# A change to a kernel

A Trainium2 kernel in raw Bass. Each change is traced through the code before it is run; then its result is given, and at the end why.

## The inputs

From the reference program:

~~~python
kernel_name = 'mk_metaformer_d2_conv_nchw128_13fca7'
~~~

The reference program's inputs, by name, type and shape:

~~~text
x: float32 [4, 128, 64, 64]
L0_conv_w_reduce: float32 [32, 128]
L0_conv_b_reduce: float32 [32]
L0_conv_w_span: float32 [392, 32]
L0_conv_b_span: float32 [392]
L0_ffn_sigma: float32 [16]
L0_ffn_phi: float32 [4096, 16]
L0_ffn_M_u: float32 [4, 3, 128, 128]
L0_ffn_M_phi_plus: float32 [4, 16, 128, 128]
L0_ffn_M_phi_minus: float32 [4, 16, 128, 128]
L0_ffn_log_weights: float32 [4]
L0_ffn_gumbel: float32 [4]
L1_conv_W_sp: float32 [16, 9]
L1_conv_b_sp: float32 [9]
L1_conv_W_o1: float32 [128, 8]
L1_conv_b_o1: float32 [8]
L1_conv_W_o2: float32 [8, 128]
L1_conv_b_o2: float32 [128]
L1_conv_W_i1: float32 [128, 8]
L1_conv_b_i1: float32 [8]
L1_conv_W_i2: float32 [8, 128]
L1_conv_b_i2: float32 [128]
L1_ffn_router_w: float32 [128, 8]
L1_ffn_router_b: float32 [8]
L1_ffn_expert_w: float32 [8, 128, 128]
L1_ffn_expert_b: float32 [8, 128]
~~~

## The kernel

This version passes the check below. Parts that the changes do not touch are left out, as marked.

~~~python
from contextlib import ExitStack
import numpy as np
import concourse.bass as bass
from concourse import mybir
F32 = mybir.dt.float32
BF16 = mybir.dt.bfloat16
ALU = mybir.AluOpType
ACT = mybir.ActivationFunctionType
AX = mybir.AxisListType
NB, C, H, W = 4, 128, 64, 64
T = H * W
P = 128
CH = 512
NCH = T // CH
NT = CH // P
# ... lines 16 to 18 left out
WP = W + 2 * PADW
RT = T // P
SLOTS = RT + KW - 1
NE = 8
# ... lines 23 to 29 stand in the diff
        self.nc, self.tag, self.ctx = nc, tag, ExitStack()
    def __enter__(self):
        return self
    def __exit__(self, *a):
        return self.ctx.__exit__(*a)
    def sb(self, name, shape, dt=F32):
        return self.ctx.enter_context(self.nc.sbuf_tensor(f"{self.tag}_{name}", shape, dt))
    def ps(self, name, shape, dt=F32):
        return self.ctx.enter_context(self.nc.psum_tensor(f"{self.tag}_{name}", shape, dt))
    def sem(self, name):
        return self.ctx.enter_context(self.nc.semaphore(f"{self.tag}_{name}"))
def split3(eng, src, tmp, hi, mid, lo, step):
    step(eng.tensor_copy(hi, src))
    step(eng.tensor_tensor(tmp, src, hi, ALU.subtract))
    step(eng.tensor_copy(mid, tmp))
    step(eng.tensor_tensor(lo, tmp, mid, ALU.subtract))
def prepare(nc, I, S):
    with Arena(nc, "prep") as A:
# ... lines 48 to 51 left out
        sg = A.sb("sg", [P, 3, KF])
# ... lines 53 to 58 left out
        mp = A.sb("mp", [P, 2, 2, KF * C])
        mu = A.sb("mu", [P, 2, 3, C])
        acc = A.sb("acc", [P, 2, KF * C])
        au = A.sb("au", [P, 3, C])
        ab = A.sb("ab", [P, KX * C])
        tmp = A.sb("tmp", [P, KX * C])
        parts = A.sb("parts", [P, 3, KX * C], BF16)
# ... lines 66 to 68 left out
        pw = A.ps("pw", [P, 512])
        pb = A.ps("pb", [1, 512])
        small_in = A.sem("small_in")
        mats_in = [A.sem(f"mats_in{k}") for k in range(2)]
# ... lines 73 to 79 left out
        parts_out = A.sem("parts_out")
# ... lines 81 to 84 left out
        def _(sp):
            sp.dma_start(lg[:, 0, :], I["lw"].partition_broadcast(P)).then_inc(small_in, 16)
            sp.dma_start(lg[:, 1, :], I["gum"].partition_broadcast(P)).then_inc(small_in, 16)
            sp.dma_start(sg[:, 0, :], I["sigma"].partition_broadcast(P)).then_inc(small_in, 16)
            sp.dma_start(wr[:], I["w_reduce"]).then_inc(small_in, 16)
            sp.dma_start(br[:], I["b_reduce"]).then_inc(small_in, 16)
            sp.dma_start(ws[:], I["w_span"]).then_inc(small_in, 16)
            sp.dma_start(bs[:], I["b_span"]).then_inc(small_in, 16)
            sp.dma_start(prio[:], I["prio"]).then_inc(small_in, 16)
            sp.dma_start(d2[:], I["d2"].rearrange("p (a b) -> p a b", a=16)).then_inc(small_in, 16)
# ... lines 95 to 105 stand in the diff
                for side in (0, WP - PADW):
                    sp.dma_start(S["XN"][b][:, side:side + PADW, :], zero[0:H, 0:PADW * C].rearrange(
                        "h (w c) -> h w c", c=C)).then_inc(out_done, 16)
                    n += 1
# ... lines 110 to 112 left out
            sp.dma_start(S["SP"][32], zero[:, 0:2 * KX]).then_inc(out_done, 16)
            sp.dma_start(S["VP"], zero[0:66, 0:NB * 66].rearrange("h (b w) -> h b w", b=NB)).then_inc(out_done, 16)
            sp.wait_ge(wc_ready, 3)
            sp.dma_start(S["WC"], wc[:]).then_inc(out_done, 16)
            sp.dma_start(S["KB"], kb[:]).then_inc(out_done, 16)
            sp.dma_start(S["D2M"], d2[:].rearrange("p a b -> p (a b)")).then_inc(out_done, 16)
            n += 5
# ... lines 120 to 127 stand in the diff
        def _(pe):
            pe.wait_ge(small_in, 16 * 9)
            pe.matmul(pw[:, 0:TAPS * NG], wr[:], ws[:], start=True, stop=True).then_inc(wprod, 1)
            pe.matmul(pb[:, 0:TAPS * NG], br[:], ws[:], start=True, stop=True).then_inc(wprod, 1)
# ... lines 132 to 139 left out
        def _(v):
# ... lines 141 to 149 left out
            v.tensor_tensor(kb[:], pb[:, 0:TAPS * NG], bs[:], ALU.add).then_inc(wc_ready, 1)
            step(v.tensor_tensor(sm[:, 2, :], lg[:, 0, :], lg[:, 1, :], ALU.add))
# ... lines 152 to 154 left out
            step(v.tensor_reduce(s1[:, 1:2], sm[:, 1, :], AX.X, ALU.add))
# ... lines 156 to 163 left out
            step(v.tensor_tensor(sm[:, 8, :], sm[:, 7, :], sm[:, 3, :], ALU.add))
            step(v.memset(mk[:], 0.0))
            for i in range(4):
                step(v.tensor_scalar(mk[:, 0:16 >> i], mk[:, 0:16 >> i], sm[:, 6, i:i + 1], None, ALU.add))
            v.tensor_tensor(d2[:], d2[:], mk[:].rearrange("p (a o) -> p a o", o=1).to_broadcast([P, 16, 4]),
                            ALU.mult).then_inc(wc_ready, 1)
            for i in range(4):
                v.wait_ge(mats_in[i % 2], 48 * (i // 2 + 1))
                wi = sm[:, 8, i:i + 1]
                for dst, src in ((acc, mp[:, i % 2]), (au, mu[:, i % 2])):
                    if i == 0:
                        last = v.tensor_scalar(dst[:], src, wi, None, ALU.mult)
                    else:
                        last = v.scalar_tensor_tensor(dst[:], src, wi, dst[:], ALU.mult, ALU.add)
                    step(last)
                v.sem_inc(mats_used, 1)
            sv = sg[:, 2, :].rearrange("p (k o) -> p k o", o=1).to_broadcast([P, KF, C])
            for x, (op, m) in enumerate(((ALU.add, 0), (ALU.subtract, 1))):
                step(v.tensor_tensor(tmp[:, 0:KF * C], acc[:, 0, :], acc[:, 1, :], op))
                step(v.tensor_tensor(ab[:, 0:KF * C].rearrange("p (k e) -> p k e", k=KF),
                                     tmp[:, 0:KF * C].rearrange("p (k e) -> p k e", k=KF), sv, ALU.mult))
                step(v.tensor_copy(ab[:, KF * C:KF * C + C], au[:, m, :]))
                step(v.tensor_copy(ab[:, KF * C + C:], au[:, 2, :]))
                if x:
                    v.wait_ge(parts_out, 48)
                split3(v, ab[:], tmp[:], parts[:, 0, :], parts[:, 1, :], parts[:, 2, :], step)
                v.sem_inc(parts_ready, 1)
def normalise_in(nc, I, S):
    NQ, D = NB * NCH, 4
    with Arena(nc, "lnc") as A:
# ... lines 194 to 260 left out
        def _(act):
# ... lines 262 to 267 left out
            with act.Fori(0, NQ // D) as i:
                for k in range(D):
                    act.wait_ge(x_turned, D * i + k + 1 + D)
                    act.wait_ge(outs[k], 64 * i + 64)
                    act.activation(xt[:, k], px[:, k].rearrange("p (t c) -> p t c", t=NT), ACT.Copy).then_inc(xt_ready, 1)
# ... lines 273 to 282 left out
                for k in range(D):
                    act.wait_ge(xn_turned, D * i + k + 1)
                    act.activation(xnc[:, k], pn[:, k], ACT.Copy).then_inc(xnc_ready, 1)
# ... lines 286 to 310 left out
SR = 4
HT = 25
def involution(nc, I, S):
# ... lines 314 to 323 left out
    with Arena(nc, "inv") as A:
# ... lines 325 to 348 left out
        def _(sp):
# ... lines 350 to 352 left out
            with sp.Fori(0, NQ // 4) as i:
                for c in range(4):
# ... lines 355 to 357 left out
                    for j in range(KW):
                        for r in range(2):
                            dst = X7[64 * r:64 * r + 64, j, bass.ds((i % 2) * (16 * C) + (3 + 4 * c) * C, CH)]
# ... lines 361 to 367 left out
        def _(pool):
# ... lines 369 to 373 left out
            with pool.Fori(0, NQ // 4) as i:
                for c in range(4):
                    q = 4 * i + c
                    for p, k in enumerate(pairs):
# ... lines 378 to 381 left out
                        pool.tensor_tensor(psm[:, p % SR, :], prod[:, slot(c, t0), :], prod[:, slot(c, t1), :],
                                           ALU.add).then_inc(pair_done, 1)
        @block.tensor
        def _(pe):
# ... lines 386 to 396 left out
            with pe.Fori(0, NQ // 4) as i:
                for c in range(4):
# ... lines 399 to 404 left out
                    for k, tt in enumerate(items):
# ... lines 406 to 409 left out
                        if len(tt) == 1:
                            pe.wait_ge(mul_done, M0 + TAPS * q + tt[0] + 1)
                            src = prod[:, slot(c, tt[0]), :]
                        else:
                            p = pairs.index(k)
                            pe.wait_ge(pair_done, NPAIR * q + NPAIR + p + 1)
                            src = psm[:, p % SR, :]
# ... lines 417 to 419 left out
        def _(act):
# ... lines 421 to 431 left out
            def load_xt(q, k):
                src = S["XT"].rearrange(tiles, p=P, t=NT)
                src = src[q] if isinstance(q, int) else src[bass.ds(q, 1)].rearrange("o p t c -> (o p) t c")
                act.dma_start(xt[:, k].rearrange("p (t c) -> p t c", t=NT), src).then_inc(xt_in[k], 16)
# ... lines 436 to 439 left out
            with act.Fori(0, NQ // 4) as i:
                for c in range(4):
# ... lines 442 to 447 left out
                    act.activation(cv[:, k], acc[:, k], ACT.Copy).then_inc(cv_ready, 1)
# ... lines 449 to 485 left out
def forward(nc, I, S):
    NU = NB * 2
    with Arena(nc, "fwd") as A:
# ... lines 489 to 502 left out
        pt = A.ps("pt", [P, 4, CH])
# ... lines 504 to 508 left out
        u_ready, turned, x1c_ready = A.sem("u_ready"), A.sem("turned"), A.sem("x1c_ready")
# ... lines 510 to 519 left out
        def _(sp):
            sp.dma_start(ident[:], I["ident"]).then_inc(const_in, 16)
            sp.dma_start(d1[:], I["d1"]).then_inc(const_in, 16)
            sp.dma_start(ph[:], I["phix"].rearrange("(q h p) k -> q h (p k)", q=P, h=16)).then_inc(const_in, 16)
            with sp.Fori(0, NU // 2) as i:
                for k in range(2):
                    sp.wait_ge(turned, 4 * (2 * i + k) + 4)
                    sp.sem_inc(passed, 1)
                    sp.wait_ge(u_ready, 2 * i + k + 1)
# ... lines 529 to 538 left out
        def _(v):
# ... lines 540 to 553 left out
            def body(n, k, more, i):
                if more:
                    v.wait_ge(u_ready, n + 2)
# ... lines 557 to 564 left out
            for n in range(2):
                v.wait_ge(f_done, 8 * NU + 2 * n + 2)
                v.tensor_copy(po[:, 1, 8 * n:8 * n + 8, :].rearrange("p h m -> p (h m)"),
                              pf[:, 2 * n + 1, 0:16 * KX]).then_inc(so_ready, 1)
        @block.scalar
        def _(act):
            act.sem_inc(turned, 8)
            act.sem_inc(x1c_ready, 4)
            act.sem_inc(u_ready, 2)
# ... lines 574 to 580 left out
            def normalise(n, k):
# ... lines 582 to 587 left out
                m.then_inc(u_ready, 1)
            def body(n, k, more, i):
                if k == 0:
                    act.wait_ge(c_out, 16 * i + 16)
                for c in range(4):
                    act.wait_ge(turned, 4 * n + c + 9)
                    dst = x1c[:, 0, :].rearrange("c (q m) -> c m q", q=P)[:, 16 * k + 4 * c:16 * k + 4 * c + 4]
                    act.activation(dst, pt[:, c, :].rearrange("c (m q) -> c m q", m=4),
                                   ACT.Copy).then_inc(x1c_ready, 1)
# ... lines 597 to 599 left out
                for c in range(4):
                    act.wait_ge(f_done, 8 * n + 2 * c + 1)
                    act.activation(so[:, 0, k, 2 * c:2 * c + 2, :].rearrange("p h m -> p (h m)"),
                                   pf[:, 2 * (c % 2), :], ACT.Copy).then_inc(so_a, 1)
                for half, ready in ((0, so_a), (1, so_ready)):
                    act.wait_ge(ready, 4 * n + 6)
                    dst = S["SF"][:, 16 * half:16 * half + 16].rearrange("b f (l y h) m -> b y (f l) (h m)", y=2, l=8)
                    dst = dst[i, k] if isinstance(i, int) else dst[bass.ds(i, 1), k].rearrange("o q m -> (o q) m")
                    act.dma_start(dst, so[:, half, k].rearrange("p h m -> p (h m)")).then_inc(
                        s_out[half][k], 16)
                if k == 1:
                    act.wait_ge(x1c_ready, 4 * n + 8)
                    dst = S["X1C"][i] if isinstance(i, int) else S["X1C"][bass.ds(i, 1)].rearrange("o c t -> (o c) t")
                    act.dma_start(dst, x1c[:, 0, :]).then_inc(c_out, 16)
            normalise(0, 0)
            units(act, body)
            for n in range(2):
                act.wait_ge(f_done, 8 * NU + 2 * n + 1)
                act.activation(po[:, 0, 8 * n:8 * n + 8, :].rearrange("p h m -> p (h m)"),
                               pf[:, 2 * n, 0:16 * KX], ACT.Copy).then_inc(so_a, 1)
# ... lines 620 to 629 left out
        def _(pe):
# ... lines 631 to 639 left out
            def body(n, k, more, i):
                pe.wait_ge(u_ready, n + 3)
# ... lines 642 to 657 left out
def filters(nc, I, S):
    with Arena(nc, "flt") as A:
        sp_ = A.sb("sp", [P, 2, 2, 2 * KX])
        fw = A.sb("fw", [P, 2, 2, 2, NF2])
        vv = A.sb("vv", [KX, 2, 2 * NF2])
        tmp = A.sb("tmp", [KX, 2, 2 * NF2])
        parts = A.sb("parts", [KX, 2, 3, 2, 2 * NF2], BF16)
        pv = A.ps("pv", [KX, 2, 2, 256])
        loads = [A.sem(f"loads{k}") for k in range(2)]
# ... lines 667 to 671 left out
        def _(sp):
            for f in range(NF1):
# ... lines 674 to 676 left out
                sp.dma_start(sp_[:, k, 0], spx[f]).then_inc(loads[k], 16)
                sp.dma_start(sp_[:, k, 1], spx[16 + f]).then_inc(loads[k], 16)
                sp.dma_start(fw[:, k], I["fw"][f].rearrange("b (p s f) -> b p s f", p=2, s=4)[:, :, 0:2]).then_inc(loads[k], 16)
        @block.tensor
        def _(pe):
            for f in range(NF1):
                k = f % 2
                pe.wait_ge(loads[k], 48 * (f // 2) + 48)
                if f >= 2:
                    pe.wait_ge(chain, 4 * (f - 1))
                for x in range(2):
                    for part in range(2):
                        m = pe.matmul(pv[:, k, x], sp_[:, k, part, x * KX:x * KX + KX],
                                      fw[:, k, part].rearrange("b s f -> b (s f)"), start=part == 0, stop=part == 1)
                m.then_inc(v_done, 1)
        @block.vector
        def _(v):
# ... lines 694 to 698 left out
            for f in range(NF1):
# ... lines 700 to 703 left out
                split3(v, pv[:, k], tmp[:], parts[:, k, 0], parts[:, k, 1], parts[:, k, 2], step)
                v.sem_inc(parts_ready, 1)
        @block.scalar
        def _(act):
            for f in range(NF1):
                k = f % 2
                act.wait_ge(parts_ready, f + 1)
                for s in range(3):
                    act.dma_start(S["VS"][s, f].rearrange("k x c f -> k x (c f)"), parts[:, k, s]).then_inc(outs[k], 16)
            for k in range(2):
# ... lines 714 to 731 stand in the diff
        in_v = [A.sem(f"in_v{k}") for k in range(2)]
        in_s = [A.sem(f"in_s{k}") for k in range(2)]
# ... lines 734 to 740 stand in the diff
                return ap[i]
            n = len(ap.shape)
            names = [f"x{k}" for k in range(n)]
            return ap[bass.ds(i, 1)].rearrange(f"{' '.join(names)} -> ({names[0]} {names[1]}) {' '.join(names[2:])}")
        @block.gpsimd
        def _(sp):
# ... lines 747 to 753 stand in the diff
                                 one(S["VS"][part], f).rearrange("k x c f -> k (x c f)")).then_inc(in_v[k], 16)
                sp.dma_start(F[:, k].rearrange("b p s f -> b (p s f)"), one(I["fw"], f)).then_inc(in_s[k], 16)
                for part in range(2):
                    src = S["SF"].rearrange("n f b m -> f b n m")
                    sp.dma_start(Ss[:, k, part], one(src, f + 16 * part)).then_inc(in_s[k], 16)
            load(0, 0)
            load(1, 1)
# ... lines 761 to 768 stand in the diff
                sp.wait_ge(in_s[k], 48 * (NF1 // 2 + 1))
        @block.tensor
        def _(pe):
            def second_step(f, k, unit):
# ... lines 773 to 901 stand in the diff
        F = A.sb("f", [P, 2, 3, P])
        to = A.sb("to", [P, 2, 2, 2 * CH])
        pt = A.ps("pt", [P, 2, 2, 2 * CH])
        loads = [A.sem(f"loads{k}") for k in range(2)]
# ... lines 906 to 908 left out
        def f_loop(eng, body):
            with eng.Fori(0, NF1 // 2) as i:
                for k in range(2):
                    body(2 * i + k, k, i)
            body(NF1 - 1, 0, NF1 // 2)
        def at(ap, f):
            return ap[f] if isinstance(f, int) else ap[bass.ds(f, 1)].rearrange("o p m -> (o p) m")
        @block.gpsimd
# ... lines 917 to 936 stand in the diff
        @block.scalar
        def _(act):
            act.sem_inc(tr, 2)
# ... lines 940 to 942 left out
            def body(f, k, i):
                act.wait_ge(t_out[k], 32 * i + 32)
                act.wait_ge(t_done, 2 * f + 5)
                act.activation(to[:, k, 0, :], pt[:, k, 0, :], ACT.Copy).then_inc(tr, 1)
            f_loop(act, body)
        @block.vector
        def _(v):
            def body(f, k, i):
                v.wait_ge(t_out[k], 32 * i + 32)
                v.wait_ge(t_done, 2 * f + 6)
                v.tensor_copy(to[:, k, 1, :], pt[:, k, 1, :]).then_inc(ti, 1)
            f_loop(v, body)
        @block.sync
        def _(sp):
            def body(f, k, i):
                for c, ready in ((0, tr), (1, ti)):
                    sp.wait_ge(ready, f + 3)
                    sp.dma_start(at(S["TD"], f + 16 * c), to[:, k, c, :]).then_inc(t_out[k], 16)
            f_loop(sp, body)
            for k in range(2):
                sp.wait_ge(t_out[k], 32 * (NF1 // 2 + 1 - k) + 32)
def tokens_back(nc, I, S, X):
    HB = 32
    D = 4
    with Arena(nc, "bck") as A:
        d2 = A.sb("d2", [P, 64])
        Tt = A.sb("t", [P, D, 2 * NB * C])
        px = A.ps("px", [P, 2, 8, 64])
        const_in = A.sem("const_in")
        loads = [A.sem(f"loads{k}") for k in range(D)]
# ... lines 973 to 980 left out
        def _(pool):
            src = S["TD"][0:32].rearrange("f (l h) m -> h (f l) m", l=4)
            with pool.Fori(0, HB // D) as i:
                for k in range(D):
                    pool.wait_ge(x_done, D * i + k + 1)
                    pool.dma_start(Tt[:, k], src[bass.ds(D * i + k, 1)].rearrange("o q m -> (o q) m")).then_inc(loads[k], 16)
        @block.tensor
        def _(pe):
            pe.sem_inc(x_done, D)
            pe.wait_ge(const_in, 32)
            with pe.Fori(0, HB // D) as i:
                for k in range(D):
                    pe.wait_ge(loads[k], 16 * i + 16)
# ... lines 994 to 998 left out
        def _(v):
            v.sem_inc(x_added, 2)
            v.wait_ge(const_in, 32)
            with v.Fori(0, HB // D) as i:
                for k in range(D):
# ... lines 1004 to 1006 left out
                    v.tensor_tensor(xs, px[:, k % 2].rearrange("c (x b) q -> c x b q", x=2), xs, ALU.add).then_inc(x_added, 1)
def ln_tensor(pe, onesm, src, pm, pvar, sq, s, n, credit=0, depth=2):
    for j in range(depth):
        pe.wait_ge(s["src"], depth * n + j + 1 + credit)
        pe.wait_ge(s["d"], depth * n + j + 1)
        pe.matmul(pm[:, j], onesm[:], src(j), start=True, stop=True).then_inc(s["mean"], 1)
# ... lines 1013 to 1016 left out
def ln_vector(v, src, pm, d, sd, out, s, n, depth=2):
    for j in range(depth):
        v.wait_ge(s["mean"], depth * n + j + 1)
        v.wait_ge(s["out"], depth * n + j + 1)
        v.tensor_tensor(d[:, j], src(j), pm[:, j], ALU.subtract).then_inc(s["d"], 1)
# ... lines 1022 to 1024 left out
def ln_scalar(act, d, sq, sd, pvar, eps, s, n, depth=2):
# ... lines 1026 to 1033 left out
    for j in range(depth):
        act.wait_ge(s["sd"], depth * n + j + 1 + depth)
        act.activation(sd[:, j], sd[:, j], ACT.Exp, scale=-0.5).then_inc(s["rs"], 1)
def ln_sems(A, tag):
    return {k: A.sem(f"{tag}_{k}") for k in ("src", "mean", "d", "sq", "var", "sd", "rs", "out")}
def second_norm(nc, I, X, XN, pool4):
    NQ, D = NB * NCH, 4
    with Arena(nc, "ln2") as A:
# ... lines 1042 to 1054 left out
        def _(pool):
            pool.memset(onesm[:], 1.0 / C).then_inc(set_up, 1)
            pool.memset(eps[:], EPS_C).then_inc(set_up, 1)
            pool.sem_inc(s["src"], NQ)
# ... lines 1059 to 1078 left out
def gates(nc, I, XN, pool4, cosp, ci):
    with Arena(nc, "gat") as A:
# ... lines 1081 to 1090 left out
        ps = A.ps("ps", [P, 512])
# ... lines 1092 to 1096 left out
        def _(sp):
            for dst, name in ((wsp, "W_sp"), (bsp, "b_sp"), (wo1, "W_o1"), (bo1, "b_o1"), (wo2, "W_o2"),
                              (wi1, "W_i1"), (bi1, "b_i1"), (wi2, "W_i2"), (bi2, "b_i2")):
                sp.dma_start(dst[:], I[name]).then_inc(w_in, 16)
# ... lines 1101 to 1127 left out
        def _(pe):
# ... lines 1129 to 1133 left out
            pe.matmul(ps[0:8, 16:16 + NB], wi1[:], gap[:], start=True, stop=True).then_inc(pe_done, 1)
# ... lines 1135 to 1140 left out
def image(nc, S, XN, ci):
    with Arena(nc, "img") as A:
# ... lines 1143 to 1155 left out
        def _(act):
            for q in range(NB * NCH):
# ... lines 1158 to 1160 left out
                act.activation(vr[:, q % 4], pv[:, q % 4], ACT.Copy).then_inc(vr_ready, 1)
# ... lines 1162 to 1170 left out
def experts(nc, I, S, X, cosp, out):
    GR = 2048
    NGR, GC, GT = NB * T // GR, GR // CH, GR // P
    NCHAIN = 20
    NM = NE - 2
    with Arena(nc, "moe") as A:
# ... lines 1177 to 1203 left out
        def _(sp):
            for dst, src in ((ident[:], I["ident"]), (ew[:], I["expert_w"]), (rw[:], I["router_w"]),
                             (rb[:], I["router_b"].partition_broadcast(P)), (prio[:], I["prio8"])):
                sp.dma_start(dst, src).then_inc(const_in, 16)
# ... lines 1208 to 1210 left out
            dst = out.rearrange("b c (h n m) -> b h n c m", h=2, n=GC)
# ... lines 1212 to 1219 left out
        def _(pool):
# ... lines 1221 to 1225 left out
            pool.sem_inc(s["src"], 1)
# ... lines 1227 to 1231 left out
            with pool.Fori(0, NGR) as i:
                pool.wait_ge(conv_done, GC * i + GC)
                for ti in range(3):
                    src = rows[bass.ds(i // 2, 1), bass.ds((i % 2) * 32 + ti, 32), :]
                    for tj in range(3):
                        pool.dma_start(v9[3 * ti + tj:3 * ti + tj + 1], src[:, :, tj:tj + W]).then_inc(v9_in, 16)
        @block.tensor
        def _(pe):
# ... lines 1240 to 1251 left out
            with pe.Fori(0, NGR) as i:
# ... lines 1253 to 1256 left out
                for h in range(GC // 2):
                    for j in range(2):
                        n = 2 * h + j
                        pe.wait_ge(s["src"], GC * i + n + 1)
# ... lines 1261 to 1283 left out
        def _(act):
# ... lines 1285 to 1287 left out
            with act.Fori(0, NGR) as i:
                act.wait_ge(conv_done, GC * i + GC)
                act.activation(cs[:], cosp[:, bass.ds(i // 2, 1), :].rearrange("p o c -> p (o c)"), ACT.Copy).then_inc(cs_ready, 1)
# ... lines 1291 to 1295 left out
                for t in range(GT):
                    act.wait_ge(lg_done, (GT + 1) * i + t + 2)
                    act.wait_ge(yt_used, GT * i + max(t, 2))
                    for k in range(2):
                        act.activation(yt[:, t % 3, k], ex[:, 2 * (t % 3) + k, 0:C], ACT.Identity,
                                       scale=gb[:, 7, t, 4 * k:4 * k + 1]).then_inc(begun, 1)
                    if t == 0:
                        act.wait_ge(gt_turned, i + 1)
                        act.activation(gt[:], pl[:, P:2 * P], ACT.Copy).then_inc(gt_ready, 1)
        @block.vector
        def _(v):
# ... lines 1307 to 1339 left out
            def finish_chunk(i, n):
                v.wait_ge(yt_used, GT * i + 4 * n + 4 + 2)
                v.wait_ge(outs[n % 2], 16 * (GC // 2 * i + n // 2) + 16)
                v.tensor_tensor(fin[:, n % 2], x3[:, n], pf[:], ALU.add).then_inc(fin_ready, 1)
            with v.Fori(0, NGR) as i:
                for h in range(GC // 2):
                    for n in (2 * h, 2 * h + 1):
                        v.wait_ge(conv_done, GC * i + n + 1 + GC)
                        v.tensor_tensor(x3[:, n], X[:, bass.ds(i * GR + n * CH, CH)], pf[:], ALU.add).then_inc(s["src"], 1)
                    v.wait_ge(s["src"], GC * i + 2 * h + 3)
                    ln_vector(v, lambda j: x3[:, 2 * h + j], pm, d, sd, lambda j: z[:, 2 * h + j], s, (GC // 2) * i + h)
                gate(i)
                for t in range(GT):
                    v.wait_ge(lg_done, (GT + 1) * i + t + 2)
                    for m in range(NM):
                        k, e = m % 2, m // 2 + 1
                        src, ge = ex[:, 2 * (t % 3) + k, C * e:C * e + C], gb[:, 7, t, 4 * k + e:4 * k + e + 1]
# ... lines 1357 to 1360 left out
                        v.scalar_tensor_tensor(yt[:, t % 3, k], src, ge, yt[:, t % 3, k],
                                               ALU.mult, ALU.add).then_inc(mixed, 1)
# ... lines 1363 to 1378 left out
def tables():
    a, bl = np.arange(NA), np.arange(8)
    d1 = np.zeros((NA, 8, 2, 16, 8))
    th = 2 * np.pi * np.outer(a, np.arange(17)) / 32
    for k in bl:
        d1[:, k, 0, :, k] = np.cos(th[:, 0:16])
        d1[:, k, 1, 0, k] = np.cos(th[:, 16])
        d1[:, k, 1, 1:, k] = -np.sin(th[:, 1:16])
    b, f2 = np.arange(P), np.arange(NF2)
    fw = np.zeros((NF1, P, 2, 4, NF2))
    fi = np.zeros((NF1, NF2, 3, P))
    for f1 in range(NF1):
        f = f1 + 32 * f2
        for z in range(2):
            t = 2 * np.pi * (np.outer(b + z, f) % 4096) / 4096
            c, s = np.cos(t), np.sin(t)
            fw[f1, :, 0, 2 * z:2 * z + 2] = np.stack([c, -s], 1)
            if f1 not in (0, 16):
                fw[f1, :, 1, 2 * z:2 * z + 2] = np.stack([s, c], 1)
        t = 2 * np.pi * (np.outer(f, b) % 4096) / 4096
        w = (1.0 if f1 in (0, 16) else 2.0) / 4096
        fi[f1] = np.stack([np.cos(t), np.sin(t), -np.sin(t)], 1) * w
    d2 = np.zeros((32, 4, NA, 4))
    for k in range(4):
        d2[0:17, k, :, k] = np.cos(2 * np.pi * np.outer(np.arange(17), a) / 32)
        d2[17:, k, :, k] = -np.sin(2 * np.pi * np.outer(np.arange(1, 16), a) / 32)
    return {
        "ident": np.eye(P), "d1": d1.reshape(P, 2 * P), "fw": fw.reshape(NF1, P, 8 * NF2),
        "fi": fi.reshape(NF1, NF2, 3 * P), "d2": d2.reshape(P, 64),
        "prio": np.tile(np.array([4.0, 3.0, 2.0, 1.0]), (P, 1)),
        "prio8": np.tile(np.arange(8.0, 0.0, -1.0), (P, 1)),
    }
def delta():
    d = np.zeros((T, 2), np.float32)
    d[0:2, 0] = 1.0
    d[2, 1] = 1.0
    return d
def layout(a):
    g = np.ascontiguousarray
    r = {
# ... lines 1419 to 1426 stand in the diff
        "b_i2": a["L1_conv_b_i2"].reshape(-1, 1), "router_w": a["L1_ffn_router_w"], "router_b": a["L1_ffn_router_b"],
        "expert_w": a["L1_ffn_expert_w"].transpose(1, 0, 2).reshape(C, NE * C), "expert_b": a["L1_ffn_expert_b"],
    }
    return {k: g(v) for k, v in r.items()}
def build(nc, I, out, stages):
    def dram(name, shape, dt=F32):
        return nc.dram_tensor(name, shape, dt).ap()
    S = {
        "XN": dram("s_xn", [NB, H, WP, C]), "XT": dram("s_xt", [NB * T, C]),
        "XNC": dram("s_xnc", [NB * NCH, C, CH]), "X1": dram("s_x1", [NB * T, C]),
        "X1C": dram("s_x1c", [NB, C, T]), "SF": dram("s_sf", [NB, 33, P, 2 * C]), "SP": dram("s_sp", [33, P, 2 * KX]),
# ... lines 1438 to 1444 stand in the diff
def kernel(**inputs):
    import concourse.bacc as bacc
    from concourse.bass_utils import run_bass_kernel_spmd
    nc = bacc.Bacc("TRN2", target_bir_lowering=False, num_devices=1)
    arrays, I = {}, {}
    for name, a in layout({k: np.asarray(v) for k, v in inputs.items()}).items():
        arrays[f"in_{name}"] = a
        I[name] = nc.dram_tensor(f"in_{name}", a.shape, mybir.dt.from_np(a.dtype), kind="ExternalInput").ap()
    for name, a in tables().items():
        a = a.astype(np.float32)
        arrays[f"table_{name}"] = a
        I[name] = nc.dram_tensor(f"table_{name}", a.shape, F32, kind="ExternalInput").ap()
# ... lines 1457 to 1460 left out
~~~

## The check

Each version is built for the chip and then run in the instruction-level simulator with its race detector on. The run must end, and the outputs must be finite and agree with the reference within bounds. A version can fail by a data race, a semaphore race, a deadlock, NaN or inf, wrong values, a read of memory that it has not written, or a refusal by the build. The simulator fills memory that was never written with NaN and refuses most reads of bytes that still belong to an earlier tile. The race detector takes semaphore waits and drains, with what follows from them, as order. Queue order serves between TensorE's matmuls and transposes, except in the row-tile case below; on another engine it does not order a compute instruction's write after an earlier compute instruction's read, whatever the distance. It also counts as data races, when nothing orders them, two engines on one PSUM bank and 32-partition quadrant, reads included; two matmuls from different row tiles of one tiling mode into one bank and quadrant; and two Pool instructions in which different Q7 cores both read or both write the same 16 partitions, the cores being counted from each operand's start partition. A wait on an engine's compute instruction covers its earlier compute instructions. Most reads of SBUF or PSUM bytes last written under another tensor's name are refused, padding included.

## Change 1, to the kernel above

~~~diff
--- before.py
+++ after.py
@@ -23,7 +23,7 @@
 KF = 16
 KX = KF + 2
 NF1, NF2, NA = 17, 128, 16
-FT = 32
+FT = 64
 EPS_C, EPS_T = 1e-6, 1e-5
 class Arena:
     def __init__(self, nc, tag):
@@ -95,11 +95,11 @@
             for i in range(4):
                 if i > 1:
                     sp.wait_ge(mats_used, i - 1)
-                sp.dma_start(mp[:, i % 2, 0, :].rearrange("d (k e) -> d k e", k=KF),
-                             I["Mpp"][i].rearrange("k d e -> d k e")).then_inc(mats_in[i % 2], 16)
-                sp.dma_start(mp[:, i % 2, 1, :].rearrange("d (k e) -> d k e", k=KF),
-                             I["Mpm"][i].rearrange("k d e -> d k e")).then_inc(mats_in[i % 2], 16)
-                sp.dma_start(mu[:, i % 2], I["Mu"][i].rearrange("k d e -> d k e")).then_inc(mats_in[i % 2], 16)
+                sp.dma_start(mp[:, i % 2, 0, :].rearrange("e (k d) -> e k d", k=KF),
+                             I["Mpp"][i].rearrange("k e d -> e k d")).then_inc(mats_in[i % 2], 16)
+                sp.dma_start(mp[:, i % 2, 1, :].rearrange("e (k d) -> e k d", k=KF),
+                             I["Mpm"][i].rearrange("k e d -> e k d")).then_inc(mats_in[i % 2], 16)
+                sp.dma_start(mu[:, i % 2], I["Mu"][i].rearrange("k e d -> e k d")).then_inc(mats_in[i % 2], 16)
             sp.wait_ge(zero_ready, 1)
             n = 0
             for b in range(NB):
@@ -120,8 +120,8 @@
             for x in range(2):
                 sp.wait_ge(parts_ready, x + 1)
                 for s in range(3):
-                    sp.dma_start(S["AS"][x, s].rearrange("k d e -> d k e"), parts[:, s, :].rearrange(
-                        "d (k e) -> d k e", k=KX)).then_inc(parts_out, 16)
+                    sp.dma_start(S["AS"][x, s].rearrange("k e d -> e k d"), parts[:, s, :].rearrange(
+                        "e (k d) -> e k d", k=KX)).then_inc(parts_out, 16)
             sp.wait_ge(parts_out, 96)
             sp.wait_ge(out_done, 16 * n)
         @block.tensor
@@ -714,18 +714,21 @@
                 act.wait_ge(outs[k], 48 * ((NF1 + 1 - k) // 2))
 V_PARTS, A_PARTS = (0, 0, 1, 0, 1, 2), (0, 1, 0, 2, 1, 0)
 KROWS = KX * len(V_PARTS)
+YR = 5 * NB
 def spectrum(nc, I, S):
     NTL = NF2 // FT
-    UF = 12 * NB
+    NUN = 2 * NTL
+    NPR = C // 8
+    UB = 3 * NB
     with Arena(nc, "spc") as A:
         AS = A.sb("as", [KROWS, 2, C, C], BF16)
         V = A.sb("v", [KROWS, 2, 2, 2, NF2], BF16)
-        G = A.sb("g", [P, FT, 4, C])
-        U = A.sb("u", [P, 2, NF2 * UF + 32])
+        G = A.sb("g", [P, C, 2, FT])
+        U = A.sb("u", [P, 2, 9, NB, NF2])
         Ss = A.sb("s", [P, 2, 2, NB, 2 * C])
         F = A.sb("f", [P, 2, 2, 4, NF2])
-        yo = A.sb("yo", [P, 8, C])
-        pg = A.ps("pg", [P, 4, 512])
+        yo = A.sb("yo", [P, 2, FT // 4, C])
+        pg = A.ps("pg", [P, 2, 2, 512])
         pu = A.ps("pu", [P, 2, 512])
         py = A.ps("py", [P, 2, 4, C])
         as_in = A.sem("as_in")
@@ -734,7 +737,7 @@
         u_done, u_ready = A.sem("u_done"), A.sem("u_ready")
         g_done, ga, gd = A.sem("g_done"), A.sem("ga"), A.sem("gd")
         y_done, ya, yd = A.sem("y_done"), A.sem("ya"), A.sem("yd")
-        y_out, pad_ready = A.sem("y_out"), A.sem("pad_ready")
+        y_out = [A.sem(f"y_out{k}") for k in range(2)]
         block = A.ctx.enter_context(nc.Block())
         def one(ap, i):
             if isinstance(i, int):
@@ -747,7 +750,7 @@
             for g, part in enumerate(A_PARTS):
                 for x in range(2):
                     sp.dma_start(AS[KX * g:KX * g + KX, x].rearrange("k e d -> k (e d)"),
-                                 S["AS"][x, part].rearrange("k d e -> k (d e)")).then_inc(as_in, 16)
+                                 S["AS"][x, part].rearrange("k e d -> k (e d)")).then_inc(as_in, 16)
             def load(f, k):
                 for g, part in enumerate(V_PARTS):
                     sp.dma_start(V[KX * g:KX * g + KX, k].rearrange("k x c f -> k (x c f)"),
@@ -761,8 +764,8 @@
             with sp.Fori(0, NF1 // 2) as i:
                 for k in range(2):
                     f = 2 * i + k
-                    sp.wait_ge(u_done, 3 * NB * (f + 1))
-                    sp.wait_ge(g_done, 32 * NTL * (f + 1))
+                    sp.wait_ge(u_done, UB * (f + 1))
+                    sp.wait_ge(g_done, NPR * NUN * (f + 1))
                     load((f + 2) % NF1, k)
             for k in range(2):
                 sp.wait_ge(in_v[k], 96 * (NF1 // 2 + 1))
@@ -773,129 +776,131 @@
                 b, g = divmod(unit, 3)
                 ph = 0 if g == 1 else 1
                 fo = 2 if g == 0 else 0
-                n = 3 * NB * f + unit
-                pe.wait_ge(u_ready, n + 1)
+                pe.wait_ge(u_ready, UB * f + unit + 1)
                 for part in range(2):
                     m = pe.matmul(pu[:, unit % 2, 0:2 * NF2], Ss[:, k, part, b, ph * C:ph * C + C],
                                   F[:, k, part, fo:fo + 2].rearrange("b s f -> b (s f)"),
                                   start=part == 0, stop=part == 1)
                 m.then_inc(u_done, 1)
-            def make_g(f, k, t):
-                n = NTL * f + t
-                for j in range(32):
-                    pe.wait_ge(ga if j % 2 == 0 else gd, 16 * n + j // 2 + 1)
-                    for e in range(4):
-                        for x in range(2):
-                            m = pe.matmul(pg[:, j % 4, 128 * e + 64 * x:128 * e + 64 * x + 64],
-                                          AS[:, x, :, 4 * j + e],
-                                          V[:, k, x, :, FT * t:FT * t + FT], start=True, stop=True)
+            def make_g(f, k, t, x, last):
+                n = NUN * f + 2 * t + x
+                for p in range(NPR):
+                    pe.wait_ge(ga if p % 2 == 0 else gd, NPR // 2 * n + p // 2 + 1)
+                    for e in range(8):
+                        m = pe.matmul(pg[:, p % 2, e // 4, 2 * FT * (e % 4):2 * FT * (e % 4) + 2 * FT],
+                                      AS[:, x, 8 * p + e, :], V[:, k, x, :, FT * t:FT * t + FT], start=True, stop=True)
                     m.then_inc(g_done, 1)
-            def make_y(f, k, t):
-                n = NTL * f + t
-                if t == 0:
-                    pe.wait_ge(u_ready, 3 * NB * (f + 1) + 2)
-                pe.wait_ge(ga, 16 * n + 18)
-                pe.wait_ge(gd, 16 * n + 18)
-                for g in range(8):
-                    if g % 4 == 0:
-                        pe.wait_ge(ya if g == 0 else yd, n + 1)
-                    for c, base in enumerate((8, 2, 6, 0)):
-                        for j in range(4):
-                            fr = FT * t + 4 * g + j
-                            w = U[:, k, UF * fr + NB * base:UF * fr + NB * base + 32]
-                            m = pe.matmul(py[32 * j:32 * j + 32, g // 4, g % 4, :], w, G[:, 4 * g + j, c, :],
-                                          start=c == 0, stop=c == 3, skip_group_check=True)
-                    if g % 4 == 3:
-                        m.then_inc(y_done, 1)
+                    if not last and p in (4, 9, NPR - 1):
+                        second_step(f + 1, 1 - k, 3 * (2 * t + x) + (4, 9, NPR - 1).index(p))
+            def make_y(f, k, t, x):
+                n = NUN * f + 2 * t + x
+                if t == 0 and x == 0:
+                    pe.wait_ge(u_ready, UB * (f + 1) + 2)
+                pe.wait_ge(ga, NPR // 2 * (n + 1) + 1)
+                pe.wait_ge(gd, NPR // 2 * (n + 1) + 1)
+                for h in range(FT // 16):
+                    if x == 0:
+                        pe.wait_ge(yd if h < 2 else ya, FT // 16 * (NTL * f + t) + h + (1 if h < 2 else -1))
+                    else:
+                        pe.wait_ge(ya if h < 2 else yd, FT // 16 * (NTL * f + t) + h + (3 if h < 2 else 1))
+                    for g in range(4 * h, 4 * h + 4):
+                        for c in range(2):
+                            for j in range(4):
+                                s0 = 3 * (1 - c) + 1 - x
+                                w = U[:, k, s0:s0 + 5, :, FT * t + 4 * g + j].rearrange("d s b -> d (s b)")
+                                m = pe.matmul(py[32 * j:32 * j + YR, h % 2, g % 4, :], w,
+                                              G[:, :, c, 4 * g + j], start=c == 0, stop=c == 1, skip_group_check=True)
+                    m.then_inc(y_done, 1)
             pe.wait_ge(in_s[0], 48)
-            for unit in range(3 * NB):
+            for unit in range(UB):
                 second_step(0, 0, unit)
             pe.wait_ge(as_in, 16 * 12)
-            pe.wait_ge(pad_ready, 1)
             def body(f, k, i, last):
                 pe.wait_ge(in_v[k], 96 * (f // 2) + 96 if isinstance(f, int) else 96 * i + 96)
+                if not last:
+                    pe.wait_ge(in_s[1 - k], 48 * i + 48 + 48 * k)
                 for t in range(NTL):
-                    if not last:
-                        if t == 0:
-                            pe.wait_ge(in_s[1 - k], 48 * i + 48 + 48 * k)
-                        for unit in range(3 * t, 3 * t + 3):
-                            second_step(f + 1, 1 - k, unit)
-                    make_g(f, k, t)
-                    make_y(f, k, t)
+                    for x in range(2):
+                        make_g(f, k, t, x, last)
+                        make_y(f, k, t, x)
             with pe.Fori(0, NF1 // 2) as i:
                 for k in range(2):
                     body(2 * i + k, k, i, False)
             body(NF1 - 1, 0, NF1 // 2, True)
-        def g_out(j):
-            return G[:, :, :, 4 * j:4 * j + 4].rearrange("d f c e -> d e c f")
-        def g_in(j):
-            return pg[:, j % 4, :].rearrange("d (e c f) -> d e c f", e=4, c=4)
+        def g_out(n, p):
+            return G[:, 8 * p:8 * p + 8].rearrange("d e c f -> d (e c f)")
+        def g_in(p):
+            return pg[:, p % 2].rearrange("d o m -> d (o m)")
         def f_loop(eng, body):
             with eng.Fori(0, NF1 // 2) as i:
                 for k in range(2):
                     body(2 * i + k, k, False)
             body(NF1 - 1, 0, True)
+        NH = FT // 16
         @block.scalar
         def _(act):
             act.sem_inc(u_ready, 2)
-            act.sem_inc(ga, 2)
-            act.sem_inc(gd, 2)
-            act.sem_inc(ya, 1)
-            act.sem_inc(yd, 1)
+            act.sem_inc(ga, 1)
+            act.sem_inc(gd, 1)
+            act.sem_inc(ya, 2)
+            act.sem_inc(yd, 2)
             act.sem_inc(y_done, 1)
-            act.sem_inc(y_out, 64)
+            act.sem_inc(y_out[0], 64)
+            act.sem_inc(y_out[1], 64)
             def u_out(f, k, unit):
                 b, g = divmod(unit, 3)
-                act.wait_ge(u_done, 3 * NB * f + unit + 1)
-                dst = U[:, k, 0:NF2 * UF].rearrange("d (f s b) -> d b s f", s=12, b=NB)[:, b]
-                src = pu[:, unit % 2, 0:2 * NF2]
-                act.activation(dst[:, 2 * g], src[:, NF2:], ACT.Copy, scale=-1.0)
-                act.activation(dst[:, 2 * g + 1], src[:, 0:NF2], ACT.Copy)
-                act.activation(dst[:, 2 * g + 6:2 * g + 8], src.rearrange("d (s f) -> d s f", s=2),
-                               ACT.Copy).then_inc(u_ready, 1)
-            for unit in range(3 * NB):
+                act.wait_ge(u_done, UB * f + unit + 1)
+                src = pu[:, unit % 2, 0:2 * NF2].rearrange("d (s f) -> d s f", s=2)
+                act.activation(U[:, k, g, b], src[:, 1], ACT.Copy, scale=-1.0)
+                act.activation(U[:, k, 3 + g:9:3, b], src, ACT.Copy).then_inc(u_ready, 1)
+            for unit in range(UB):
                 u_out(0, 0, unit)
             def body(f, k, last):
                 for t in range(NTL):
-                    n = NTL * f + t
-                    if not last:
-                        act.wait_ge(y_done, 2 * NTL * f + 1)
-                        for unit in range(3 * t, 3 * t + 3):
-                            u_out(f + 1, 1 - k, unit)
-                    act.wait_ge(y_done, 2 * n + 1)
-                    for j in range(0, 32, 2):
-                        act.wait_ge(g_done, 32 * n + j + 1)
-                        act.activation(g_out(j), g_in(j), ACT.Copy).then_inc(ga, 1)
-                    act.wait_ge(y_out, 64 * n + 64)
-                    act.wait_ge(y_done, 2 * n + 2)
-                    act.activation(yo[:, 0:4, :], py[:, 0], ACT.Copy).then_inc(ya, 1)
+                    for x in range(2):
+                        n = NUN * f + 2 * t + x
+                        act.wait_ge(y_done, NH * n + 1)
+                        for p in range(0, NPR, 2):
+                            act.wait_ge(g_done, NPR * n + p + 1)
+                            act.activation(g_out(n, p), g_in(p), ACT.Copy).then_inc(ga, 1)
+                            if not last and p in (4, 10):
+                                u_out(f + 1, 1 - k, 3 * (2 * t + x) + (4, 10).index(p))
+                        if not last:
+                            u_out(f + 1, 1 - k, 3 * (2 * t + x) + 2)
+                        if x == 0:
+                            act.wait_ge(y_out[t], 64 * f + 64)
+                            for h in range(NH):
+                                act.wait_ge(y_done, NH * n + h + 2)
+                                act.activation(yo[:, t, 4 * h:4 * h + 4, :], py[:, h % 2], ACT.Copy).then_inc(ya, 1)
             f_loop(act, body)
         @block.vector
         def _(v):
-            v.memset(U[:, :, NF2 * UF:], 0.0).then_inc(pad_ready, 1)
             def body(f, k, last):
                 for t in range(NTL):
-                    n = NTL * f + t
-                    v.wait_ge(y_done, 2 * n + 1)
-                    for j in range(1, 32, 2):
-                        v.wait_ge(g_done, 32 * n + j + 1)
-                        v.tensor_copy(g_out(j), g_in(j)).then_inc(gd, 1)
-                    v.wait_ge(y_out, 64 * n + 64)
-                    v.wait_ge(y_done, 2 * n + 3)
-                    v.tensor_copy(yo[:, 4:8, :], py[:, 1]).then_inc(yd, 1)
+                    for x in range(2):
+                        n = NUN * f + 2 * t + x
+                        v.wait_ge(y_done, NH * n + 1)
+                        for p in range(1, NPR, 2):
+                            v.wait_ge(g_done, NPR * n + p + 1)
+                            v.tensor_copy(g_out(n, p), g_in(p)).then_inc(gd, 1)
+                        if x == 1:
+                            for h in range(NH):
+                                v.wait_ge(y_done, NH * n + h + 2)
+                                v.wait_ge(ya, NH * (NTL * f + t) + h + 3)
+                                y = yo[:, t, 4 * h:4 * h + 4, :]
+                                v.tensor_tensor(y, py[:, h % 2], y, ALU.add).then_inc(yd, 1)
             f_loop(v, body)
         @block.sync
         def _(sp):
             dst = S["YD"].rearrange("f (t g j) r e -> f t j r g e", t=NTL, j=4)
             def body(f, k, last):
                 for t in range(NTL):
-                    n = NTL * f + t
-                    sp.wait_ge(ya, n + 2)
-                    sp.wait_ge(yd, n + 2)
+                    sp.wait_ge(yd, NH * (NTL * f + t + 1) + 2)
                     for j in range(4):
-                        sp.dma_start(one(dst[:, t, j], f), yo[32 * j:32 * j + 16]).then_inc(y_out, 16)
+                        sp.dma_start(one(dst[:, t, j], f), yo[32 * j:32 * j + YR, t]).then_inc(y_out[t], 16)
             f_loop(sp, body)
-            sp.wait_ge(y_out, 64 * NF1 * NTL + 64)
+            for t in range(NTL):
+                sp.wait_ge(y_out[t], 64 * NF1 + 64)
 def inverse(nc, I, S):
     with Arena(nc, "ivs") as A:
         Y = A.sb("y", [P, 2, 2, 2, CH])
@@ -917,20 +922,21 @@
         def _(pool):
             def body(f, k, i):
                 pool.wait_ge(t_done, 2 * f + 2)
-                pool.dma_start(Y[:, k].rearrange("p x c m -> p (x c m)"),
-                               at(S["YD"].rearrange("f p r e -> f p (r e)"), f)).then_inc(loads[k], 16)
+                for part in range(2):
+                    src = S["YD"][:, :, 3 * NB * part:3 * NB * part + 2 * NB].rearrange("f p r e -> f p (r e)")
+                    pool.dma_start(Y[:, k, part].rearrange("p x m -> p (x m)"), at(src, f)).then_inc(loads[k], 16)
                 pool.dma_start(F[:, k].rearrange("p s b -> p (s b)"), at(I["fi"], f)).then_inc(loads[k], 16)
             f_loop(pool, body)
         @block.tensor
         def _(pe):
             pe.sem_inc(t_done, 4)
             def body(f, k, i):
-                pe.wait_ge(loads[k], 32 * i + 32)
+                pe.wait_ge(loads[k], 48 * i + 48)
                 for c, free in ((0, tr), (1, ti)):
                     pe.wait_ge(free, f + 1)
                     for x in range(2):
                         for part, w in enumerate(((0, 2), (1, 0))[c]):
-                            m = pe.matmul(pt[:, k, c, CH * x:CH * x + CH], F[:, k, w, :], Y[:, k, x, part, :],
+                            m = pe.matmul(pt[:, k, c, CH * x:CH * x + CH], F[:, k, w, :], Y[:, k, part, x, :],
                                           start=part == 0, stop=part == 1)
                     m.then_inc(t_done, 1)
             f_loop(pe, body)
@@ -1419,8 +1425,8 @@
         "x": a["x"].reshape(NB, C, T), "w_reduce": a["L0_conv_w_reduce"], "b_reduce": a["L0_conv_b_reduce"].reshape(-1, 1),
         "w_span": a["L0_conv_w_span"].reshape(NG, TAPS, 32).transpose(2, 1, 0).reshape(32, -1),
         "b_span": a["L0_conv_b_span"].reshape(NG, TAPS).T.reshape(1, -1),
-        "sigma": a["L0_ffn_sigma"], "phix": np.concatenate([a["L0_ffn_phi"], delta()], 1), "Mu": a["L0_ffn_M_u"], "Mpp": a["L0_ffn_M_phi_plus"],
-        "Mpm": a["L0_ffn_M_phi_minus"], "lw": a["L0_ffn_log_weights"], "gum": a["L0_ffn_gumbel"],
+        "sigma": a["L0_ffn_sigma"], "phix": np.concatenate([a["L0_ffn_phi"], delta()], 1), "Mu": a["L0_ffn_M_u"].transpose(0, 1, 3, 2),
+        "Mpp": a["L0_ffn_M_phi_plus"].transpose(0, 1, 3, 2), "Mpm": a["L0_ffn_M_phi_minus"].transpose(0, 1, 3, 2), "lw": a["L0_ffn_log_weights"], "gum": a["L0_ffn_gumbel"],
         "W_sp": a["L1_conv_W_sp"], "b_sp": a["L1_conv_b_sp"].reshape(-1, 1), "W_o1": a["L1_conv_W_o1"],
         "b_o1": a["L1_conv_b_o1"].reshape(-1, 1), "W_o2": a["L1_conv_W_o2"], "b_o2": a["L1_conv_b_o2"],
         "W_i1": a["L1_conv_W_i1"], "b_i1": a["L1_conv_b_i1"].reshape(-1, 1), "W_i2": a["L1_conv_W_i2"],
@@ -1438,7 +1444,7 @@
         "WC": dram("s_wc", [P, TAPS * NG]), "KB": dram("s_kb", [1, TAPS * NG]), "D2M": dram("s_d2m", [P, 64]),
         "AS": dram("s_as", [2, 3, KX, C, C], BF16), "VP": dram("s_vp", [66, NB, 66]),
         "VS": dram("s_vs", [3, NF1, KX, 2, 2, NF2], BF16),
-        "YD": dram("s_yd", [NF1, NF2, 16, C]), "TD": dram("s_td", [33, P, 2 * NB * C]),
+        "YD": dram("s_yd", [NF1, NF2, YR, C]), "TD": dram("s_td", [33, P, 2 * NB * C]),
     }
     for f in stages:
         f(nc, I, S, out) if f is layer_one else f(nc, I, S)
~~~

### Trace

1. The diff, in order.
   - `FT` 32→64, so `NTL` = 2, `NUN` = 4, `NPR` = 16, `UB` = 12 and `NH` = 4.
   - prepare: `mp`, `mu` and `S["AS"]` are loaded and stored with e on partitions.
   - spectrum tiles: `G`, `U`, `yo`, `pg` change shape. `y_out` becomes two semaphores and `pad_ready` goes.
   - gpsimd: the axis names of the AS load and the `g_done` count change.
   - tensor: `make_g` runs per x with `second_step` inside. `make_y` writes 20 rows per quadrant of `py` in four h steps.
   - scalar/vector: new evacuation. Scalar copies x=0 from `py` and vector adds x=1.
   - sync: stores `YR` = 20 rows.
   - inverse: reads two row ranges of `YD` and `loads` counts 48.
   - layout: the M matrices are transposed. `YD` has 20 rows.

2. Space in spectrum, bytes per partition: AS 65536, V 2048, G 128·2·64·4 = 65536, U 2·9·4·128·4 = 36864, Ss 16384, F 8192, yo 2·16·128·4 = 16384. The sum is 210944. The old one was 65536+2048+65536+49408+16384+8192+4096 = 211200. The new total is 256 bytes smaller and under about 208 KiB. PSUM is pg 4 banks, pu 2, py 2, which makes 8.

3. Is the transposition consistent? Layout swaps the last two axes, so `mp` holds [e, k, d]. `parts` goes to `S["AS"]` as `k e d`, and AS rows are (e d). The stationary `AS[:, x, 8 * p + e, :]` is [108, 128 d], so the output partition is d, as before. The `sv` scale depends on k only, so the axis swap leaves it alone.

4. Do the U slots give the right product? Slots 0–2 hold −Im, 3–5 Re, 6–8 Im. `U[:, k, 3 + g:9:3, b]` for g=0 names 3 and 6, shape [128, 2, 128], equal to src. For x=0, c=0 uses slots 4..8 and c=1 uses 1..5. Rows 0–1 are Re·Gr − Im·Gi for g1, g2, and rows 3–4 are Im·Gr + Re·Gi. For x=1 the starts are 3 and 0, giving g0, g1. The old bases 8, 2, 6, 0 paired x=0 with g1, g2 and x=1 with g0, g1, so the values agree. Row block 2 is unused, and inverse skips it with `3 * NB * part:3 * NB * part + 2 * NB`.

5. Does `make_g` deadlock? `ga` starts at 1. n=0, p=0 asks for 1, and p=2 asks for 2, given by scalar's copy of p=0. `u_ready` is 14 after the prologue, and `second_step(1, 1, 0)` asks for 13. Unit 2, at p=15, asks for 15, given by `u_out` unit 0 at scalar's p=4, which needs `u_done` 13 from PE's p=4. The trailing `u_out` unit 2 needs `u_done` 15, issued at PE p=15. No cycle shows. Middle trip n=5: p=0 asks for 41, exactly 1 + 8·5.

6. Can G, U or the loaded inputs be overwritten early? G writers wait `y_done` ≥ 4n+1, which is every earlier `make_y`. U[1-k] was last read by f−1, inside the same count. `load` waits `g_done` ≥ 64(f+1) and `u_done` ≥ 12(f+1). `yo[:, t]` is rewritten by scalar after `y_out[t]` ≥ 64f+64, the four stores of the previous f. These waits suffice.

7. The accumulation flags: each (g, j) runs start at c=0 and then c=1, and the next g begins later in that quadrant. Different j are different quadrants, so one group's clearing of bits does not reach an open one.

8. Which `py` rows exist? The output is `py[32 * j:32 * j + YR, h % 2, g % 4, :]` with YR = 20, from a w of 5·4 = 20 columns. Rows 20–31, 52–63, 84–95 and 116–127 are written by no matmul. The removed code used 32 columns of U and a zero pad, filling every quadrant. The Trainium skill's PSUM page says the inactive partitions of a written quadrant keep their data untouched; only their bits get set.

9. Who reads those rows? Scalar: `act.activation(yo[:, t, 4 * h:4 * h + 4, :], py[:, h % 2], ACT.Copy)`. It covers all 128 partitions. At f=0, t=0, x=0, h=0 it waits `y_done` ≥ 2, then reads 48 rows never written under the name `py`. They hold either the NaN fill or bytes of an earlier stage's PSUM tensors, such as forward's `pf`. No memset of `py` appears in the printed body. That only the first 20 rows of each quadrant are stored by `yo[32 * j:32 * j + YR, t]` does not remove the read. Vector's add repeats it for x=1. This follows on every schedule.

10. Are the `py` banks freed in time? `ya` starts at 2, and scalar's copy h of round m = 2f+t makes it 4m+h+3. PE at x=0, h=2 rewrites bank `py[:, 0]`, which needs copy 0, hence 4m+3. Its wait is `ya` ≥ 4m+2−1 = 4m+1. For m=0 that is 1, already met by the initial 2, so nothing orders PE's h=2 write after scalar's h=0 read. At x=1, h=0 the wait is 4m+3, where copy 2 gives 4m+5, again two short. The `yd` waits are right: x=1, h=2 asks 4m+3 and vector's h=0 add gives exactly that; x=0, h=0 asks 4m+1, the h=2 add of the round before. So a real race on PSUM exists as well.

11. Which comes first? Scalar's h=0 copy can start once h=0 completes. PE's h=2 write comes 32 matmuls of h=1 later, so the conflicting access is normally the later one.

12. Remaining places. The vector wait `ya` ≥ 4m+h+3 matches copy h. Sync waits `yd` ≥ 4(m+1)+2, all four adds, and its last wait 64·17+64 per t matches the 17 rounds of four stores. Inverse issues three DMAs per load and waits 48i+48, and operands `Y[:, k, part, x, :]` match the two-part load.

13. Weighing: the arithmetic and space hold. Two faults stand: the full-height read of `py` over 48 rows that `py` never received, and the `ya` waits two short. The first is met at the first evacuation and is certain. The race is met shortly after and is the chief alternative if a detector reports it earlier. The forecast is a refused read of unwritten or foreign PSUM bytes.

Verdict before the run: it reads memory that it has not written, or goes out of bounds (chance of passing: 4 in 100).

### Result

The version read memory that it had not written, or went out of bounds.

~~~text
RuntimeError: Attempt to read data for psum tensor spc_py (id: 12) accessed memory that's potentially conflicting with
  - fwd_pf (line 38, 
~~~

## Trying a fix

Steps 8 and 9 found it: `spc_py` is the full-height `py` read over rows no 20-row matmul fills, and `fwd_pf` is forward's `pf`; the message is cut there. Step 10's short `ya` waits are mended too. Clearing each bank once supplies the rows, sparing per-quadrant reads.

~~~diff
--- before.py
+++ after.py
@@ -801,7 +801,7 @@
                 for h in range(FT // 16):
                     if x == 0:
-                        pe.wait_ge(yd if h < 2 else ya, FT // 16 * (NTL * f + t) + h + (1 if h < 2 else -1))
+                        pe.wait_ge(yd if h < 2 else ya, FT // 16 * (NTL * f + t) + h + 1)
                     else:
-                        pe.wait_ge(ya if h < 2 else yd, FT // 16 * (NTL * f + t) + h + (3 if h < 2 else 1))
+                        pe.wait_ge(ya if h < 2 else yd, FT // 16 * (NTL * f + t) + h + (5 if h < 2 else 1))
                     for g in range(4 * h, 4 * h + 4):
                         for c in range(2):
@@ -844,5 +844,4 @@
             act.sem_inc(gd, 1)
             act.sem_inc(ya, 2)
-            act.sem_inc(yd, 2)
             act.sem_inc(y_done, 1)
             act.sem_inc(y_out[0], 64)
@@ -876,4 +875,6 @@
         @block.vector
         def _(v):
+            for h in range(2):
+                v.memset(py[:, h], 0.0).then_inc(yd, 1)
             def body(f, k, last):
                 for t in range(NTL):
~~~

The two memsets give `yd` its former initial 2, and PE's first waits, 1 and 2, each cover the clearing of their bank. Matmuls leave the spare rows at zero. The `ya` waits become 4m+3 and 4m+4, then 4m+5 and 4m+6, exactly scalar's copies 0 to 3, none of which needs a later PE step, so no deadlock. Space is unchanged. What remains is a fault in left-out lines or one the early stop hid. Chance of passing: 86 in 100.

The patched version passed the check.

The run confirms that the patch as a whole clears the refusal; it was not run on a chip. The two memsets define the rows that `py[:, h % 2]` reads and no store sends out. The `ya` waits at x=0 close a real race; those at x=1 add nothing, since `pe.wait_ge(ga, NPR // 2 * (n + 1) + 1)` already covers scalar's copies. No hunk was tested alone. Reading 20 rows per quadrant would mend the read too.

## Why change 1 failed

The deciding rule is the check's: most reads of SBUF or PSUM bytes last written under another tensor's name are refused, padding included. Before the change each matmul took 32 columns of `U`, with `pad_ready` guarding the zero tail, and so filled `py[32 * j:32 * j + 32, ...]`.

The race at x=0 falls under another rule of the check: two engines on one PSUM bank and quadrant need a wait between them. No run showed it.

On a chip this read alone should be harmless (not run): the copy and add work partition by partition, and `yo[32 * j:32 * j + YR, t]` stores only rows 0 to 19 of each quadrant. Only the checker objects.

The trace in hindsight. Steps 8 and 9 decided it; the message settles step 9's doubt as foreign bytes, not the NaN fill.

Step 10's race is real at x=0, h≥2: the wait is 4m+h−1, copy h−2 gives 4m+h+1, and 4m+2 already stands. The patched version asks 4m+h+1. At x=1 step 10 counts the shortage rightly (4m+h+3 against 4m+h+5) but overlooks that the `ga` wait at the head of `make_y` covers scalar's earlier `py` copies. The race at x=0 would be a bank collision on a chip if the two accesses met.

To carry over. When a matmul output is narrowed below a 32-partition quadrant, check every full-height read of that PSUM tile for rows that nothing writes under its name. When one engine's evacuation is split over two, recount each bank's free wait against the increment of the copy that last reads it.
